# A change to a kernel

A Trainium2 kernel in raw Bass. Each change is traced through the code before it is run; then its result is given, and at the end why.

## The inputs

From the reference program:

~~~python
kernel_name = 'mk_recurrent_d2_jaxref_r8_415e50'
~~~

The reference program's inputs, by name, type and shape:

~~~text
L0_attn_x: float32 [8, 512, 128]
L0_attn_Wg: float32 [128, 128]
L0_attn_bg: float32 [128]
L0_attn_Wv: float32 [128, 128]
L0_attn_bv: float32 [128]
L0_attn_Wd: float32 [128, 128]
L0_attn_bd: float32 [128]
L0_ffn_macro_w: float32 [128, 4]
L0_ffn_micro_w: float32 [4, 128, 2]
L0_ffn_gate_w: float32 [8, 128, 256]
L0_ffn_up_w: float32 [8, 128, 256]
L0_ffn_down_w: float32 [8, 256, 128]
L1_attn_Wq: float32 [128, 128]
L1_attn_bq: float32 [128]
L1_attn_Wk: float32 [128, 128]
L1_attn_bk: float32 [128]
L1_attn_Wv: float32 [128, 128]
L1_attn_bv: float32 [128]
L1_attn_Wo: float32 [128, 128]
L1_attn_bo: float32 [128]
L1_ffn_gate_w: float32 [8, 128]
L1_ffn_w1: float32 [8, 128, 128]
L1_ffn_w2: float32 [8, 128, 128]
L1_ffn_w3: float32 [8, 128, 128]
L1_ffn_w1s: float32 [1, 128, 128]
L1_ffn_w2s: float32 [1, 128, 128]
L1_ffn_w3s: float32 [1, 128, 128]
~~~

## The kernel

This version passes the check below. Parts that the changes do not touch are left out, as marked.

~~~python
import math
from contextlib import ExitStack
import concourse.bass as bass
from concourse import mybir
ALU = mybir.AluOpType
ACT = mybir.ActivationFunctionType
AX_X = mybir.AxisListType.X
F32 = mybir.dt.float32
I32 = mybir.dt.int32
U32 = mybir.dt.uint32
F32R = mybir.dt.float32r
P = 128
SEQS = 8
TPS = 4
SEQ = TPS * P
TILES = SEQS * TPS
HALVES = 2
HT = TILES // HALVES
HSEQ = SEQS // HALVES
# ... lines 20 to 35 left out
FT1 = TOPK1 * HT + E1 - 1
QUAD = 4
QUADS = -(-FT1 // QUAD)
# ... lines 39 to 45 stand in the diff
MAGIC = float(1 << 23)
C_ID, C_LOWER, C_CAUSAL, C_ONES = (i * P for i in range(4))
C_FALL = C_CAUSAL + SEQ
# ... lines 49 to 54 left out
):
    ctx = ExitStack()
    with ctx:
        def sb(name, shape, dt=F32):
            return ctx.enter_context(nc.sbuf_tensor(name, shape, dt))
        def sem(name):
            return ctx.enter_context(nc.semaphore(name))
# ... lines 62 to 66 left out
        out_t = out.rearrange("b (t p) d -> b p t d", p=P)
# ... lines 68 to 71 left out
        ps = ctx.enter_context(nc.psum_tensor("ps", [P, 8, 512], F32))
# ... lines 73 to 81 left out
        a1w = sb("a1w", [P, 3 * P])
        a1b = sb("a1b", [P, 3])
        a1bn = sb("a1bn", [P, 2])
        a1b1 = sb("a1b1", [P, 2])
# ... lines 86 to 106 left out
            new = [sb(*b) for b in last]
            return old + (new[:-1] if short > 0 else new)
        xa = sb("xa", [P, TILES, P])
# ... lines 110 to 116 stand in the diff
        sT = sb("sT", [P, TILES, P])
        xn1T = sT[:, :, :].rearrange("p t d -> p (t d)")
        ya = xnT[:, :].rearrange("p (t d) -> p t d", d=P)
# ... lines 120 to 141 left out
        tg, tv, e_qk, gy = in_one_place(
# ... lines 143 to 150 left out
        mv1 = sb("mv1", [P, 2, TPS, 2])
        var1 = sb("var1", [P, 2, TPS])
        rstd1 = sb("rstd1", [P, 2, TPS])
        vo = sb("vo", [P, 2, TPS, P + 1])
        lg = sb("lg", [P, HALVES, HT, E1])
        e1 = sb("e1", [P, HT, E1])
        ahead = sb("ahead", [P, 2 * TPS, E1, E1])
# ... lines 158 to 161 left out
        den = sb("den", [P, TPS])
# ... lines 163 to 187 left out
        sorted1_sb = (sorted1_sb0, sorted1_sb1)
        xnb = (xnb0, sT[:, 0:HT, :])
        lgT, td, scan, rows1_0 = in_one_place(
            [[("lgT", [NR, 2, SEQ], F32), ("td", [P, 2, SEQ], F32), ("scan", [P, 2, SEQ], F32)]],
            [("rows1_0", [P, 24, P], F32)])
        LEFT = TILES - HT - GROUPS + 1
        def row1(h, t, pick_k):
            if h > 0:
                return rows1_1[:, TOPK1 * t + pick_k, :]
            if pick_k > 0:
                return rows1_0[:, t, :]
            return sorted_sb[:, SORTED + t, 0:P] if t < LEFT else rows1_0[:, HT + t - LEFT, :]
        names = """dummy_set warm consts_in attn0_in attn1_in experts0_in down0_in experts1_in zeroed zeroed1 zero_tile pool_const
            chain vars rstds normed turned xnT_ready routed lgT_ready lg_turned scored rows_ready
# ... lines 202 to 208 stand in the diff
            r_turned r_xT r_gu r_sg r_h r_hturned r_hT r_down r_y
            o_sum o_silu o_xo""".split()
        s = {n: sem(n) for n in names}
        x_in = [sem(f"x_in{q}") for q in range(SEQS)]
# ... lines 213 to 219 stand in the diff
        gathered1 = [sem(f"gathered1_{q}") for q in range(SEQS)]
        def wait(eng, name, value):
            if not (isinstance(value, int) and value <= 0):
                eng.wait_ge(s[name] if isinstance(name, str) else name, value)
        FREE = 16
        scattered = [sem(f"scattered{h}") for h in range(HALVES)]
        def seq_of(tiles, q):
# ... lines 227 to 232 stand in the diff
            return slice(CHUNK * c, min(CHUNK * (c + 1), FT1))
        def picks(k):
            h, j = divmod(k, HSEQ)
# ... lines 236 to 238 left out
        def _(sp):
            for q in range(SEQS):
                sp.dma_start(xa[:, TPS * q:TPS * (q + 1), :], x_t[q]).then_inc(x_in[q], 16)
                if q == 0:
                    sp.dma_start(cst[:, :], consts).then_inc(s["consts_in"], 16)
                    sp.dma_start(r0[:, :], router0).then_inc(s["consts_in"], 16)
            sp.dma_start(a0w[:, :], attn0_w).then_inc(s["attn0_in"], 16)
            sp.dma_start(a0b[:, :], attn0_b).then_inc(s["attn0_in"], 16)
            sp.wait_ge(s["zero_tile"], 1)
            sp.dma_start(sorted_rows.rearrange("(p n r) c -> p n (r c)", p=P, r=2),
                         zero_rows[:, :].unsqueeze(1).broadcast_to([P, SORTED // 2, 2 * ROW])).then_inc(s["zeroed"], 16)
            for to, src in ((a1w, attn1_w), (a1b, attn1_b), (wo, wo1), (bo, bo1)):
                sp.dma_start(to[:, :], src).then_inc(s["attn1_in"], 16)
            sp.dma_start(w0_raw[:, :], gate_up0).then_inc(s["experts0_in"], 16)
            sp.dma_start(w0d[:, :], down0).then_inc(s["down0_in"], 16)
            sp.dma_start(vg_w[:, P:P + E1], w13[:, (2 * E1 + 2) * P:]).then_inc(s["experts1_in"], 16)
# ... lines 255 to 259 left out
            sp.dma_start(w13_shared[:, :], w13[:, W13:W13 + 2 * P]).then_inc(s["experts1_in"], 16)
            sp.dma_start(w2s[:, :], w2).then_inc(s["experts1_in"], 16)
            for h in range(HALVES):
                sp.wait_ge(scattered[h], 16 * HT)
                n = slice(FT * h, FT * (h + 1))
                sp.dma_start(sorted_sb[:, n, :], rows_t[:, n, :]).then_inc(sorted_in[h], 16)
            sp.dma_start(sorted1_rows.rearrange("(p n r) c -> p n (r c)", p=P, r=2),
                         zero_rows[:, 0:2 * P].unsqueeze(1).broadcast_to([P, HALVES * FT1 // 2, 2 * P])).then_inc(s["zeroed1"], 16)
            for h in range(HALVES):
                sp.wait_ge(s["f_y"], FT * (h + 1))
                n = slice(FT * h, FT * (h + 1))
                sp.dma_start(y_t[:, n, :], sorted_sb[:, n, 0:P]).then_inc(y_stored[h], 16)
            sp.wait_ge(y_stored[1], 16)
            for h in range(HALVES):
                sp.wait_ge(scattered1[h], 16 * TOPK1 * HT)
                for c in range(CHUNKS):
                    n = chunk_tiles(c)
                    sp.dma_start(sorted1_sb[h][:, n, :],
                                 rows1_t[:, FT1 * h + n.start:FT1 * h + n.stop, :]).then_inc(sorted1_in[h][c], 16)
                for c in range(CHUNKS):
                    n = chunk_tiles(c)
                    sp.wait_ge(s["r_y"], QUADS * h + 2 * (c + 1))
                    sp.dma_start(y1_t[:, FT1 * h + n.start:FT1 * h + n.stop, :],
# ... lines 283 to 290 stand in the diff
        @block.gpsimd
        def _(pool):
            pool.memset(minus_half[:, :], -0.5).then_inc(s["pool_const"], 1)
            pool.memset(zero_rows[:, :], 0.0).then_inc(s["zero_tile"], 1)
            pool.memset(vo[:, :, :, P:P + 1], 1.0).then_inc(s["pool_const"], 1)
            pool.wait_ge(s["pool_const"], 2)
            for q in range(SEQS):
# ... lines 298 to 309 left out
            for g in range(GROUPS):
                pool.wait_ge(s["w0_rounded"], g + 1)
                c = slice(2 * GU0 * g, 2 * GU0 * (g + 1))
                pool.tensor_tensor(w0_rest[:, c], w0_raw[:, c], w0_round[:, c].bitcast(F32),
                                   ALU.subtract).then_inc(s["w0_split"], 1)
            def row_at_hand(n, par):
                wait(pool, "f_turned", n - 1)
                wait(pool, "f_w", n - 1)
# ... lines 318 to 324 left out
            pool.wait_ge(s["slots_ready"], HALVES)
            pool.wait_ge(s["rows_ready"], SEQS)
# ... lines 327 to 333 left out
            def gather(b):
                pool.wait_ge(y_stored[b // HSEQ], 16)
                for t in range(TPS * b, TPS * (b + 1)):
                    pool.indirect_dma_start(
                        ya[:, t, :], None, sorted_y[0:FT * P * (b // HSEQ + 1)],
                        bass.IndirectOffsetOnAxis(ap=slot[:, t:t + 1], axis=0)).then_inc(gathered[b], 16)
            def rstd_of(k):
                pool.wait_ge(s["c_var"], k + 1)
                pool.tensor_tensor(rstd1[:, k % 2, :], var1[:, k % 2, :], minus_half[:, 0:TPS],
                                   ALU.pow).then_inc(s["c_rstd"], 1)
            def scatter1(h, t, pick_k):
                pool.indirect_dma_start(
                    sorted1_rows, bass.IndirectOffsetOnAxis(ap=slot1[:, h, pick_k, t:t + 1], axis=0),
                    row1(h, t, pick_k), None).then_inc(scattered1[h], 16)
            def gather1(k, pick_k):
                h, j = divmod(k, HSEQ)
                for t in range(TPS):
                    pool.indirect_dma_start(
# ... lines 352 to 365 stand in the diff
            gather(7)
            pool.wait_ge(s["zeroed1"], 16)
            pool.wait_ge(s["slots1_ready"], 1)
            for j in range(HSEQ):
                pool.wait_ge(s["c_rows"], j + 1)
                for t in range(TPS * j, TPS * (j + 1)):
                    for pick_k in range(TOPK1):
                        scatter1(0, t, pick_k)
                    if t % 3 == 2 and t < 3 * HSEQ:
                        rstd_of(HSEQ + t // 3)
            pool.wait_ge(s["slots1_ready"], 2)
            for j in range(HSEQ):
                pool.wait_ge(s["c_rows"], HSEQ + j + 1)
# ... lines 379 to 387 left out
        def _(act):
            act.wait_ge(s["dummy_set"], 1)
            nc.scalar.activation(dummy[:, 1:2], dummy[:, 0:1], ACT.Silu).then_inc(s["warm"], 1)
            def xnT_out(h, j):
                act.wait_ge(s["turned"], HSEQ * h + j + 1)
                q = HSEQ * h + j
                nc.scalar.copy(xnT[:, q * SEQ:(q + 1) * SEQ], ps[:, j, :]).then_inc(s["xnT_ready"], 1)
# ... lines 395 to 415 left out
            def rec_tanh(q, par):
                act.wait_ge(s["rec_mm"], q + 1)
                wait(act, "rec_scan", q - 1)
# ... lines 419 to 422 left out
            def rec_out(q, par):
                act.wait_ge(s["rec_turned"], q + 1)
                nc.scalar.copy(seq_of(sT, q), ps[:, 6 + par, :].rearrange("p (t d) -> p t d", d=P)).then_inc(s["rec_out"], 1)
# ... lines 426 to 440 left out
            act.wait_ge(s["rows_ready"], SEQS)
# ... lines 442 to 446 left out
            def gate_silu(n, par):
                act.wait_ge(s["f_gate"], n + 1)
                wait(act, "f_h", n - 1)
# ... lines 450 to 464 left out
            def late_slot(n):
# ... lines 466 to 468 left out
                if n - 1 < SPLIT:
                    h0T_out(n - 1, 1 - n % 2)
                else:
                    h0T_late(n - 1)
                if n - 2 >= SPLIT:
# ... lines 474 to 480 stand in the diff
                act.wait_ge(s["c_turned"], k + 1)
                nc.scalar.copy(xn1T[:, SEQ * k:SEQ * (k + 1)], ps[:, 5, :]).then_inc(s["c_xT"], 1)
            def softmax_exp(h):
                act.wait_ge(s["c_lgm"], 2 * (h + 1))
                wait(act, "c_score", h)
                nc.scalar.activation(e1[:, :, :], lg[:, h, :, :], ACT.Exp).then_inc(s["c_exp"], 1)
            def scaled_rows(k):
                h, j = divmod(k, HSEQ)
                act.wait_ge(s["c_score"], h + 1)
                for t in range(TPS * j, TPS * (j + 1)):
                    nc.scalar.activation(row1(h, t, 1), row1(h, t, 0), ACT.Copy, scale=score[:, 1, t:t + 1])
                for t in range(TPS * j, TPS * (j + 1)):
                    last = nc.scalar.activation(row1(h, t, 0), row1(h, t, 0), ACT.Copy, scale=score[:, 0, t:t + 1])
                last.then_inc(s["c_rows"], 1)
            def qk_relu(k):
# ... lines 496 to 502 stand in the diff
                nc.scalar.activation(e_qk[:, :, :], e_qk[:, :, :], ACT.Exp, scale=-1.0).then_inc(s["c_expq"], 1)
            def shared_silu(k):
                act.wait_ge(s["c_sgate"], k + 1)
                wait(act, "c_hsh", k)
                nc.scalar.activation(hs[:, 0, :], ps[:, 3, :], ACT.Silu).then_inc(s["c_sgs"], 1)
            def shared_out(k):
                act.wait_ge(s["c_sy"], k + 1)
                nc.scalar.copy(seq_of(sT, k), ps[:, 3, :].rearrange("p (t d) -> p t d", d=P)).then_inc(s["c_ysh"], 1)
            sxT_out(0, 0)
            rec_out(SEQS - 2, 0)
            rec_out(SEQS - 1, 1)
            experts0_slot(0, 0, before=0)
            experts0_slot(1, 1)
            with act.Fori(1, SPLIT // 2 - 1) as i:
                experts0_slot(2 * i, 0)
# ... lines 518 to 563 stand in the diff
                w = P * len(quad_tiles(n % QUADS))
                nc.scalar.copy(xsT[:, n % 2, 0:w], ps[:, 6, 0:w]).then_inc(s["r_xT"], 1)
            def routed_silu(n):
# ... lines 567 to 573 stand in the diff
                act.wait_ge(s["r_hturned"], n + 1)
                wait(act, "r_down", n - 1)
                w = P * len(quad_tiles(n % QUADS))
                nc.scalar.copy(hrT[:, n % 2, 0:w], ps[:, 5, 0:w]).then_inc(s["r_hT"], 1)
            for h in range(HALVES):
                n0, n1 = QUADS * h, QUADS * (h + 1)
# ... lines 580 to 587 left out
            def final_silu(k):
                act.wait_ge(s["o_sum"], 2 * (k + 1))
# ... lines 590 to 600 stand in the diff
        def _(pe):
            pe.wait_ge(s["consts_in"], 32)
# ... lines 603 to 607 left out
            def route(h, j):
# ... lines 609 to 612 left out
                pe.matmul(ps[0:NR, 4 + j % 2, :], r0[:, :], xnT[:, q * SEQ:(q + 1) * SEQ],
# ... lines 614 to 646 left out
            def rec_project(q, par):
                wait(pe, "rec_act", q - 1)
# ... lines 649 to 659 left out
            pe.wait_ge(s["scored"], HALVES)
            pe.wait_ge(s["attn1_in"], 16 * 4)
            pe.wait_ge(s["bias1_ready"], 1)
# ... lines 663 to 670 left out
            pe.wait_ge(s["tot_out"], HALVES)
# ... lines 672 to 678 left out
            pe.wait_ge(s["group_ready"], HALVES)
# ... lines 680 to 702 left out
            def down(n, par):
                g = group_of(behind[par])
                pe.wait_ge(s["f_hTs"], n + 1)
                wait(pe, "f_y", n)
# ... lines 707 to 745 left out
            def turn_xn1(k):
                pe.wait_ge(s["c_xn"], k + 1)
                wait(pe, "c_lg", k)
                h, j = divmod(k, HSEQ)
                if h > 0:
                    pe.wait_ge(s["tot1_out"], h)
                for t in range(TPS):
                    last = pe.transpose(ps[:, 5, t * P:(t + 1) * P], row1(h, TPS * j + t, 0), ident)
                last.then_inc(s["c_turned"], 1)
            def logits(k):
                pe.wait_ge(s["c_xT"], k + 1)
                for t in range(TPS):
                    last = pe.matmul(ps[:, 5, t * E1:(t + 1) * E1], xn1T[:, SEQ * k + t * P:SEQ * k + (t + 1) * P],
                                     vg_w[:, P:P + E1], start=True, stop=True)
                last.then_inc(s["c_logit"], 1)
            def place1(h):
                pe.wait_ge(s["counted1"], h + 1)
                pe.wait_ge(s["c_lg"], HSEQ * (h + 1))
                pe.matmul(ps[:, 5, 0:E1], lower, cum1[:, :, HT - 1], start=True, stop=True)
                pe.matmul(ps[:, 5, E1:2 * E1], ones, cum1[:, :, HT - 1], start=True, stop=True).then_inc(s["placed1"], 1)
            pe.reg_load(at_hand[0], group[0:1, 0:1])
            pe.wait_ge(s["rec_out"], FREE + SEQS - 2)
            turn_rows(0, 0)
            rec_turn(SEQS - 2, 0)
            pe.wait_ge(s["rec_act"], SEQS)
            gate(0, 0)
            rec_turn(SEQS - 1, 1)
# ... lines 773 to 775 left out
            pe.wait_ge(s["rec_out"], FREE + SEQS)
            turn_rows(1, 1)
            experts0_slot(1, 1, before=1)
            with pe.Fori(1, SPLIT // 2 - 1) as i:
                experts0_slot(2 * i, 0)
                experts0_slot(2 * i + 1, 1)
            pe.wait_ge(sorted_in[1], 16)
            for n in range(SPLIT - 2, SORTED):
# ... lines 784 to 803 stand in the diff
                last.then_inc(s["c_v"], 1)
            def shared_in(k):
                xT = xn1T[:, SEQ * k:SEQ * (k + 1)]
# ... lines 807 to 827 stand in the diff
                pe.wait_ge(s["c_hsh"], k + 1)
                for t in range(TPS):
# ... lines 830 to 865 stand in the diff
                if q % 2 == 0:
                    pe.wait_ge(sorted1_in[h][q // 2], 16)
                wait(pe, "r_xT", n)
# ... lines 869 to 871 left out
            def gate_up(n):
                h, q = divmod(n, QUADS)
# ... lines 874 to 884 stand in the diff
                pe.wait_ge(s["r_h"], n + 1)
                wait(pe, "r_hT", n)
                for i, t in enumerate(quad_tiles(n % QUADS)):
                    last = pe.transpose(ps[:, 5, i * P:(i + 1) * P], hr[:, n % 2, i * P:(i + 1) * P], ident)
                last.then_inc(s["r_hturned"], 1)
            def routed_down(n):
                pe.wait_ge(s["r_hT"], n + 1)
                wait(pe, "r_y", n)
                for i, t in enumerate(quad_tiles(n % QUADS)):
                    e = pe.snap(of_tile[n % 3][i], min_val=0, max_val=(E1 - 1) * P)
                    last = pe.matmul(ps[:, 7, i * P:(i + 1) * P], hrT[:, n % 2, i * P:(i + 1) * P],
# ... lines 896 to 901 stand in the diff
                pe.wait_ge(s["experts_ready"], h + 1)
                turn_sorted(n0)
# ... lines 904 to 910 left out
                        turn_hidden(n - 1)
                routed_down(n1 - 2)
# ... lines 913 to 924 stand in the diff
            def link(ins):
                chain[0] += 1
# ... lines 927 to 930 left out
            def stats(q):
                tiles = range(TPS * q, TPS * (q + 1))
                dve.wait_ge(x_in[q], 16)
                for t in tiles:
                    last = nc.vector.bn_stats(st[:, t, :], xa[:, t, :])
# ... lines 936 to 1013 left out
            nc.vector.tensor_scalar(a0bh[:, :], a0b[:, :], 0.5, None, ALU.mult).then_inc(s["bias0_ready"], 1)
# ... lines 1015 to 1017 left out
            nc.vector.tensor_scalar(bv_cols[:, :], ones, a1b[:, 2:3], None, ALU.mult).then_inc(s["bias1_ready"], 1)
            def rec_scan(q, par):
                dve.wait_ge(s["rec_act"], q + 1)
                nc.vector.tensor_scalar(td[:, par, :], td[:, par, :], 0.499, 0.5, ALU.mult, ALU.add).then_inc(s["rec_x"], 1)
                nc.vector.scalar_tensor_tensor(tg[:, par, :], tg[:, par, :], 1.0, tv[:, par, :],
                                               ALU.add, ALU.mult).then_inc(s["rec_x"], 1)
                dve.wait_ge(s["rec_x"], 2 * q + 2)
                wait(dve, "rec_turned", q - 1)
                nc.vector.tensor_tensor_scan(scan[:, par, :], td[:, par, :], tg[:, par, :], 0.0,
                                             ALU.mult, ALU.add).then_inc(s["rec_scan"], 1)
# ... lines 1028 to 1041 left out
            def weights(n, par):
                dve.wait_ge(s["f_row"], n + 1)
                wait(dve, "f_h", n - 1)
                nc.vector.tensor_copy(sw[:, par, :], srow[:, par, P:ROW]).then_inc(s["f_w"], 1)
            def rest_of_rows(n, par):
                dve.wait_ge(s["f_xT"], n + 1)
                nc.vector.tensor_tensor(sx_rest[:, par, :], ps[:, 7, 0:P], sx_round[:, par, :].bitcast(F32),
                                        ALU.subtract).then_inc(s["f_xr"], 1)
            def hidden(n, par):
                dve.wait_ge(s["f_sg"], n + 1)
                wait(dve, "f_hT", n - 1)
# ... lines 1053 to 1069 left out
            def hidden_late(n):
                par = n % 2
                dve.wait_ge(s["f_sg"], n + 1)
                wait(dve, "f_hT", n - 1)
# ... lines 1074 to 1079 left out
            def late_slot(n):
                par = n % 2
                if n + 1 < SPLIT:
# ... lines 1083 to 1085 left out
                if n - 2 < SPLIT:
                    result(n - 2)
                if n < SPLIT:
                    hidden(n, par)
                else:
                    hidden_late(n)
# ... lines 1092 to 1097 stand in the diff
                    last = nc.vector.bn_stats(st1[:, k % 2, t, :], xa[:, TPS * k + t, :])
                link(last)
                for t in range(TPS):
                    last = nc.vector.bn_aggr(mv1[:, k % 2, t, :], st1[:, k % 2, t, :])
                link(last)
                nc.vector.tensor_scalar(var1[:, k % 2, :], mv1[:, k % 2, :, 1], LN_EPS, None, ALU.add).then_inc(s["c_var"], 1)
            def normalised(k):
                h, j = divmod(k, HSEQ)
                dve.wait_ge(s["c_rstd"], k + 1)
                for t in range(TPS):
                    last = nc.vector.tensor_scalar(row1(h, TPS * j + t, 0), xa[:, TPS * k + t, :], mv1[:, k % 2, t, 0:1],
                                                   rstd1[:, k % 2, t:t + 1], ALU.subtract, ALU.mult)
                last.then_inc(s["c_xn"], 1)
            def logits_out(k):
                h, j = divmod(k, HSEQ)
                dve.wait_ge(s["c_logit"], k + 1)
                nc.vector.tensor_copy(lg[:, h, TPS * j:TPS * (j + 1), :],
                                      ps[:, 5, 0:TPS * E1].rearrange("p (t e) -> p t e", e=E1)).then_inc(s["c_lg"], 1)
            def ranks(p):
                h, j = divmod(p, 2)
                n = 2 * TPS
                part = slice(n * j, n * (j + 1))
                lp = lg[:, h, part, :]
                dve.wait_ge(s["c_lg"], 2 * (p + 1))
                link(nc.vector.tensor_reduce(rm[:, :], lp, AX_X, ALU.max))
                nc.vector.tensor_tensor(lp, lp, rm[:, :].unsqueeze(2).broadcast_to([P, n, E1]),
                                        ALU.subtract).then_inc(s["c_lgm"], 1)
                pairs = [P, n, E1, E1]
                dve.wait_ge(s["c_lgm"], p + 1)
                link(nc.vector.tensor_tensor(ahead[:, :, :, :], lp.unsqueeze(2).broadcast_to(pairs),
                                             lp.unsqueeze(3).broadcast_to(pairs), ALU.subtract))
                flat = ahead[:, :, :, :].rearrange("p t e o -> p t (e o)")
                before = cst[:, C_BEFORE:CONSTS].unsqueeze(1).broadcast_to([P, n, E1 * E1])
                link(nc.vector.tensor_tensor(flat, flat, before, ALU.is_gt))
                link(nc.vector.tensor_reduce(rank[:, :, :], ahead[:, :, :, :], AX_X, ALU.add))
                nc.vector.tensor_scalar(sel1[:, part, :], rank[:, :, :], float(TOPK1), None, ALU.is_lt)
                for pick_k in range(TOPK1):
                    last = nc.vector.tensor_scalar(oh1[:, pick_k, part, :], rank[:, :, :], float(pick_k), None, ALU.is_equal)
                link(last)
# ... lines 1137 to 1142 left out
            def scores_of(h):
                dve.wait_ge(s["c_exp"], h + 1)
                wait(dve, "c_rows", HSEQ * h)
# ... lines 1146 to 1151 left out
                nc.vector.tensor_tensor(score[:, :, :], score[:, :, :], rs[:, :].unsqueeze(1).broadcast_to([P, TOPK1, HT]),
                                        ALU.mult).then_inc(s["c_score"], 1)
# ... lines 1154 to 1156 left out
            def slots1(h):
# ... lines 1158 to 1163 left out
                link(nc.vector.scalar_tensor_tensor(base1[:, :], base1[:, :], float(P), tot1[:, 0:E1], ALU.mult, ALU.add))
                link(nc.vector.tensor_scalar(base1[:, :], base1[:, :], float(h * FT1 * P - 1), None, ALU.add))
                link(nc.vector.tensor_tensor(where1[:, :, :], cum1[:, :, :],
                                             base1[:, :].unsqueeze(2).broadcast_to([P, E1, HT]), ALU.add))
                link(nc.vector.tensor_tensor(
                    found1[:, :, :, :], oh1[:, :, :, :],
                    where1[:, :, :].rearrange("p e t -> p t e").unsqueeze(1).broadcast_to([P, TOPK1, HT, E1]), ALU.mult))
                link(nc.vector.tensor_reduce(slot1_f[:, :, :], found1[:, :, :, :], AX_X, ALU.add))
                nc.vector.tensor_copy(slot1[:, h, :, :], slot1_f[:, :, :]).then_inc(s["slots1_ready"], 1)
                if h == 0:
                    link(nc.vector.tensor_tensor_scan(tile1[:, :], ones[0:1, 0:FT1], ones[0:1, 0:FT1], -1.0, ALU.mult, ALU.add))
                link(nc.vector.tensor_tensor(past1[:, :, :], tile1[:, :].unsqueeze(2).broadcast_to([1, FT1, E1 - 1]),
                                             ends1[0:1, 0:E1 - 1].unsqueeze(1).broadcast_to([1, FT1, E1 - 1]), ALU.is_ge))
# ... lines 1177 to 1183 stand in the diff
                nc.vector.tensor_tensor(vo[:, k % 2, :, 0:P], ps[:, 2, :].rearrange("p (t c) -> p t c", c=P),
                                        bv_wo[:, :].unsqueeze(1).broadcast_to([P, TPS, P]), ALU.add).then_inc(s["c_vo"], 1)
# ... lines 1186 to 1192 stand in the diff
                dve.wait_ge(s["c_sup"], k + 1)
# ... lines 1194 to 1221 stand in the diff
            def routed_out(n):
                h, q = divmod(n, QUADS)
                dve.wait_ge(s["r_down"], n + 1)
                tiles = quad_tiles(q)
                nc.vector.tensor_copy(sorted1_sb[h][:, tiles.start:tiles.stop, :],
                                      ps[:, 7, 0:P * len(tiles)].rearrange("p (t c) -> p t c", c=P)).then_inc(s["r_y"], 1)
            def total(k):
                dve.wait_ge(gathered1[k], 16 * TPS * TOPK1)
                dve.wait_ge(s["c_ysh"], k + 1)
                sums = fy[:, 2 * TPS * (k % 2):2 * TPS * (k % 2) + TPS, :]
                nc.vector.tensor_tensor(sums, seq_of(sT, k), picks(k)[:, 0], ALU.add).then_inc(s["o_sum"], 1)
                dve.wait_ge(s["o_sum"], 2 * k + 1)
                nc.vector.tensor_tensor(sums, sums, picks(k)[:, 1], ALU.add).then_inc(s["o_sum"], 1)
            def result1(k):
# ... lines 1236 to 1243 stand in the diff
            experts0_slot(0, 0, before=0)
            experts0_slot(1, 1, before=1)
            with dve.Fori(1, SPLIT // 2 - 1) as i:
                experts0_slot(2 * i, 0)
                experts0_slot(2 * i + 1, 1)
# ... lines 1249 to 1306 stand in the diff
                    routed_hidden(n)
                    if n > n0 + 1:
# ... lines 1309 to 1322 stand in the diff
                    result1(k - 1)
            result1(SEQS - 1)
# ... lines 1325 to 1374 left out
~~~

## The check

Each version is built for the chip and then run in the instruction-level simulator with its race detector on. The run must end, and the outputs must be finite and agree with the reference within bounds. A version can fail by a data race, a semaphore race, a deadlock, NaN or inf, wrong values, a read of memory that it has not written, or a refusal by the build. The simulator fills memory that was never written with NaN and refuses most reads of bytes that still belong to an earlier tile.

## Change 1, to the kernel above

~~~diff
--- before.py
+++ after.py
@@ -39,7 +39,8 @@
 CHUNK = 2 * QUAD
 CHUNKS = -(-FT1 // CHUNK)
 SPLIT = 20
-FRONT_AT = 26
+GATED_AT = (25, 27, 29, 31)
+TURNED_AT = (28, 30, 32, 34)
 LN_EPS = 1e-5
 TOPK_EPS = 1e-9
 ATT_EPS = 1e-6
@@ -110,7 +111,7 @@
         xnT = sb("xnT", [P, SEQS * SEQ])
         sorted_sb, sorted1_sb0, xo = in_one_place(
             [[("sorted_sb", [P, FT + TILES, ROW], F32)]],
-            [("sorted1_sb0", [P, FT1, P], F32), ("xo", [P, SEQ], F32)])
+            [("sorted1_sb0", [P, FT1, P], F32), ("xo", [P, 2, SEQ], F32)])
         rows = sorted_sb[:, FT:FT + TILES, :]
         slot = sb("slot", [P, TILES], U32)
         group = sb("group", [1, SORTED], I32)
@@ -202,7 +203,7 @@
             counted placed tot_out slots_ready group_ready bias0_ready bias1_ready
             rec_mm rec_act rec_x rec_scan rec_turned rec_out fused fused_out
             w0_rounded w0_split f_row f_turned f_w f_xT f_xr f_gate f_up f_sg f_h f_hT f_hTs f_down f_y
-            c_gy c_var c_rstd c_xn c_turned c_xT c_logit c_lg c_lgm c_exp c_score c_rows
+            c_gy c_var c_rstd c_xnp c_xn c_turned c_xT c_logit c_lg c_lgm c_exp c_score c_rows
             c_q c_k c_relu c_expq c_qkT c_v c_vo
             c_a c_at c_num c_s1 c_sgate c_sup c_sgs c_hsh c_sy c_ysh
             counted1 placed1 tot1_out slots1_ready experts_ready
@@ -213,7 +214,7 @@
         sorted_in = [sem(f"sorted_in{h}") for h in range(HALVES)]
         y_stored = [sem(f"y_stored{h}") for h in range(HALVES)]
         gathered = [sem(f"gathered{q}") for q in range(SEQS)]
-        o_stored = sem("o_stored")
+        o_stored = [sem(f"o_stored{par}") for par in range(2)]
         scattered1 = [sem(f"scattered1_{h}") for h in range(HALVES)]
         sorted1_in = [[sem(f"sorted1_in{h}_{c}") for c in range(CHUNKS)] for h in range(HALVES)]
         y1_stored = [sem(f"y1_stored{h}") for h in range(HALVES)]
@@ -227,6 +228,8 @@
             return tiles[:, bass.ds(q * TPS, TPS), :]
         def tile_at(tiles, n):
             return tiles[:, bass.ds(n, 1), :].rearrange("p o c -> p (o c)")
+        AT_BANK = (0, 6)
+        GU_BANK = (3, 0)
         def quad_tiles(q):
             return range(QUAD * q, min(QUAD * (q + 1), FT1))
         def chunk_tiles(c):
@@ -283,8 +286,9 @@
                                  sorted1_sb[h][:, n, :]).then_inc(y1_stored[h], 16)
             for k in range(SEQS):
                 sp.wait_ge(s["o_xo"], k + 1)
-                sp.dma_start(out_t[k], xo[:, :].rearrange("p (t d) -> p t d", d=P)).then_inc(o_stored, 16)
-            sp.wait_ge(o_stored, 16 * SEQS)
+                sp.dma_start(out_t[k], xo[:, k % 2, :].rearrange("p (t d) -> p t d", d=P)).then_inc(o_stored[k % 2], 16)
+            for par in range(2):
+                sp.wait_ge(o_stored[par], 16 * SEQS // 2)
             for h in range(HALVES):
                 sp.wait_ge(y_stored[h], 16)
                 sp.wait_ge(y1_stored[h], 16 * CHUNKS)
@@ -352,14 +356,21 @@
                         picks(k)[:, pick_k, t, :], None, sorted1_y[0:FT1 * P * (h + 1)],
                         bass.IndirectOffsetOnAxis(ap=slot1[:, h, pick_k, TPS * j + t:TPS * j + t + 1], axis=0),
                     ).then_inc(gathered1[k], 16)
+            def normalised(k):
+                rstd_of(k)
+                pool.wait_ge(s["c_rstd"], k + 1)
+                for t in range(TPS):
+                    last = pool.tensor_scalar(row1(0, TPS * k + t, 0), xa[:, TPS * k + t, :], mv1[:, k % 2, t, 0:1],
+                                              rstd1[:, k % 2, t:t + 1], ALU.subtract, ALU.mult)
+                last.then_inc(s["c_xn"], 1)
             gather(0)
             gather(1)
-            rstd_of(0)
             gather(2)
-            rstd_of(1)
+            normalised(0)
             gather(3)
-            rstd_of(2)
-            rstd_of(3)
+            normalised(1)
+            normalised(2)
+            normalised(3)
             gather(4)
             gather(5)
             gather(6)
@@ -474,7 +485,7 @@
                     result_late(n - 2)
             def gy_silu(k):
                 act.wait_ge(gathered[k], 16 * TPS)
-                wait(act, "c_xn", k - 1)
+                wait(act, "c_var", k - 1)
                 nc.scalar.activation(gy[:, k % 2, :].rearrange("p (t d) -> p t d", d=P), seq_of(ya, k),
                                      ACT.Silu).then_inc(s["c_gy"], 1)
             def xn1T_out(k):
@@ -496,7 +507,7 @@
                 for i, name in enumerate(("c_q", "c_k")):
                     act.wait_ge(s[name], k + 1)
                     wait(act, "c_qkT", 2 * k)
-                    nc.scalar.activation(e_qk[:, i, :], ps[:, i, :], ACT.Relu, bias=a1bn[:, i:i + 1],
+                    nc.scalar.activation(e_qk[:, i, :], ps[:, AT_BANK[k % 2] + i, :], ACT.Relu, bias=a1bn[:, i:i + 1],
                                          scale=-1.0).then_inc(s["c_relu"], 1)
             def qk_exp(k):
                 act.wait_ge(s["c_relu"], 2 * (k + 1))
@@ -518,46 +529,37 @@
                 experts0_slot(2 * i + 1, 1)
             for n in range(SPLIT - 2, SORTED):
                 late_slot(n)
-                k, step = divmod(n - FRONT_AT, 2)
-                if step == 0 and -1 <= k < HSEQ - 1:
-                    if k < 0:
-                        act.wait_ge(s["bias1_ready"], 1)
-                    gy_silu(k + 1)
-                if step == 0 and 1 <= k <= HSEQ:
-                    xn1T_out(k - 1)
+                if n == SPLIT:
+                    act.wait_ge(s["bias1_ready"], 1)
+                for k in range(HSEQ):
+                    if n == GATED_AT[k] - 1:
+                        gy_silu(k)
+                    if n == TURNED_AT[k]:
+                        xn1T_out(k)
             h0T_late(SORTED - 1)
             result_late(SORTED - 2)
             result_late(SORTED - 1)
             softmax_exp(0)
             for k in range(HSEQ):
                 scaled_rows(k)
-            qk_relu(0)
-            qk_exp(0)
-            shared_silu(0)
-            shared_out(0)
-            qk_relu(1)
-            qk_exp(1)
-            shared_silu(1)
-            gy_silu(4)
-            gy_silu(5)
-            shared_out(1)
-            qk_relu(2)
-            qk_exp(2)
-            shared_silu(2)
-            xn1T_out(4)
-            gy_silu(6)
-            shared_out(2)
-            xn1T_out(5)
-            qk_relu(3)
-            qk_exp(3)
-            shared_silu(3)
-            gy_silu(7)
-            xn1T_out(6)
-            shared_out(3)
-            xn1T_out(7)
+            def attention_step(k):
+                if k is not None:
+                    qk_relu(k)
+                    qk_exp(k)
+                    shared_silu(k)
+                    shared_out(k)
+            attention_step(0)
+            attention_step(1)
+            for k in range(HSEQ, SEQS):
+                gy_silu(k)
+                if k > HSEQ:
+                    xn1T_out(k - 1)
+            xn1T_out(SEQS - 1)
             softmax_exp(1)
+            attention_step(2)
             for k in range(HSEQ, SEQS):
                 scaled_rows(k)
+            attention_step(3)
             def xsT_out(n):
                 act.wait_ge(s["r_turned"], n + 1)
                 wait(act, "r_gu", n - 1)
@@ -567,7 +569,7 @@
                 act.wait_ge(s["r_gu"], n + 1)
                 wait(act, "r_h", n - 1)
                 m = len(quad_tiles(n % QUADS))
-                both = ps[:, 3:5, :].rearrange("p b (t c) -> p (b t) c", c=2 * P)
+                both = ps[:, GU_BANK[n % 2]:GU_BANK[n % 2] + 2, :].rearrange("p b (t c) -> p (b t) c", c=2 * P)
                 nc.scalar.activation(sgr[:, n % 2, 0:m * P].rearrange("p (t c) -> p t c", c=P), both[:, 0:m, 0:P],
                                      ACT.Silu).then_inc(s["r_sg"], 1)
             def hrT_out(n):
@@ -590,11 +592,10 @@
                 nc.scalar.activation(fy[:, 2 * TPS * (k % 2) + TPS:2 * TPS * (k % 2) + 2 * TPS, :],
                                      fy[:, 2 * TPS * (k % 2):2 * TPS * (k % 2) + TPS, :], ACT.Silu).then_inc(s["o_silu"], 1)
             for k in range(HSEQ, SEQS):
-                qk_relu(k)
-                qk_exp(k)
-                shared_silu(k)
-                shared_out(k)
-                final_silu(k - HSEQ)
+                attention_step(k)
+                if k > HSEQ:
+                    final_silu(k - HSEQ - 1)
+            final_silu(HSEQ - 1)
             for k in range(HSEQ, SEQS):
                 final_silu(k)
         @block.tensor
@@ -784,20 +785,22 @@
                 if n == SPLIT:
                     pe.wait_ge(s["experts1_in"], 16 * 7)
                 late_slot(n)
-                k, step = divmod(n - FRONT_AT - 2, 2)
-                if step == 0 and 0 <= k < HSEQ:
-                    turn_xn1(k)
-                if step == 1 and 0 <= k < HSEQ:
-                    logits(k)
+                for k in range(HSEQ):
+                    if n == TURNED_AT[k]:
+                        turn_xn1(k)
+                    if n == TURNED_AT[k] + 1:
+                        logits(k)
             down(SORTED - 2, 0)
             turn_h0_late(SORTED - 1)
             down(SORTED - 1, 1)
             pe.wait_ge(s["f_y"], SORTED)
             def attention_in(k):
-                wait(pe, "c_s1", k)
+                bank = AT_BANK[k % 2]
+                wait(pe, "c_s1", k - 1)
+                wait(pe, "c_at", TPS * k)
                 xT = xn1T[:, SEQ * k:SEQ * (k + 1)]
-                pe.matmul(ps[:, 0, :], a1w[:, 0:P], xT, start=True, stop=True).then_inc(s["c_q"], 1)
-                pe.matmul(ps[:, 1, :], a1w[:, P:2 * P], xT, start=True, stop=True).then_inc(s["c_k"], 1)
+                pe.matmul(ps[:, bank, :], a1w[:, 0:P], xT, start=True, stop=True).then_inc(s["c_q"], 1)
+                pe.matmul(ps[:, bank + 1, :], a1w[:, P:2 * P], xT, start=True, stop=True).then_inc(s["c_k"], 1)
                 for t in range(TPS):
                     last = pe.matmul(ps[:, 2, t * P:(t + 1) * P], xT[:, t * P:(t + 1) * P], vg_w[:, 0:P],
                                      start=True, stop=True)
@@ -807,21 +810,22 @@
                 wait(pe, "c_ysh", k)
                 pe.matmul(ps[:, 3, :], w13_shared[:, 0:P], xT, start=True, stop=True).then_inc(s["c_sgate"], 1)
                 pe.matmul(ps[:, 4, :], w13_shared[:, P:2 * P], xT, start=True, stop=True).then_inc(s["c_sup"], 1)
-            SCORE_BANK = (0, 1, 2, 2)
             SCORE_AT = (0, 0, 0, 2 * P)
-            def scores(k):
+            def scores(k, ahead=True):
                 pe.wait_ge(s["c_qkT"], 2 * (k + 1))
-                pe.wait_ge(s["c_vo"], k + 1)
                 for sr in range(TPS):
+                    if sr == 2:
+                        pe.wait_ge(s["c_vo"], k + 1 + ahead)
                     o = SCORE_AT[sr]
-                    pe.matmul(ps[:, SCORE_BANK[sr], o:o + SEQ - sr * P], kT[:, sr * P:(sr + 1) * P], qT[:, sr * P:SEQ],
+                    bank = AT_BANK[k % 2] + sr if sr < 2 else 2
+                    pe.matmul(ps[:, bank, o:o + SEQ - sr * P], kT[:, sr * P:(sr + 1) * P], qT[:, sr * P:SEQ],
                               start=True, stop=True).then_inc(s["c_a"], 1)
             def attend(k):
                 pe.wait_ge(s["c_at"], TPS * (k + 1))
                 for c in range(TPS):
                     o = (c % 2) * (P + 1)
                     for sr in range(c + 1):
-                        last = pe.matmul(ps[:, c // 2, o:o + P + 1], at[:, sr, c * P:(c + 1) * P], vo[:, k % 2, sr, :],
+                        last = pe.matmul(ps[:, AT_BANK[k % 2] + c // 2, o:o + P + 1], at[:, sr, c * P:(c + 1) * P], vo[:, k % 2, sr, :],
                                          start=(sr == 0), stop=(sr == c))
                 last.then_inc(s["c_num"], 1)
             def shared_down(k):
@@ -830,36 +834,29 @@
                     last = pe.matmul(ps[:, 3, t * P:(t + 1) * P], hs[:, 1, t * P:(t + 1) * P], w2s[:, E1 * P:(E1 + 1) * P],
                                      start=True, stop=True)
                 last.then_inc(s["c_sy"], 1)
-            attention_in(0)
-            shared_in(0)
-            place1(0)
-            scores(0)
-            shared_down(0)
-            attend(0)
-            attention_in(1)
-            shared_in(1)
-            scores(1)
-            shared_down(1)
+            def attention_start(k, half=None):
+                attention_in(k)
+                shared_in(k)
+                if half is not None:
+                    place1(half)
+                shared_down(k)
+            def attention_step(k):
+                attention_in(k + 1)
+                scores(k)
+                shared_in(k + 1)
+                attend(k)
+                shared_down(k + 1)
+            attention_start(0, half=0)
+            attention_step(0)
+            scores(1, ahead=False)
             attend(1)
-            attention_in(2)
-            shared_in(2)
-            turn_xn1(4)
-            scores(2)
-            logits(4)
-            shared_down(2)
-            turn_xn1(5)
-            attend(2)
-            logits(5)
-            attention_in(3)
-            shared_in(3)
-            turn_xn1(6)
-            scores(3)
-            logits(6)
-            shared_down(3)
-            turn_xn1(7)
+            for k in range(HSEQ, SEQS):
+                turn_xn1(k)
+                logits(k)
+            attention_start(2, half=1)
+            attention_step(2)
+            scores(3, ahead=False)
             attend(3)
-            logits(7)
-            place1(1)
             of_tile = [[pe.alloc_register(f"expert{i}_{t}") for t in range(QUAD)] for i in range(3)]
             def turn_sorted(n):
                 h, q = divmod(n, QUADS)
@@ -874,11 +871,11 @@
                 for i, t in enumerate(quad_tiles(q)):
                     pe.reg_load(of_tile[n % 3][i], expert[0:1, FT1 * h + t:FT1 * h + t + 1])
                 pe.wait_ge(s["r_xT"], n + 1)
-                wait(pe, "r_h", n)
+                wait(pe, "r_h", n - 1)
                 for i, t in enumerate(quad_tiles(q)):
                     e = pe.snap(of_tile[n % 3][i], min_val=0, max_val=(E1 - 1) * P)
                     o = (i % 2) * 2 * P
-                    last = pe.matmul(ps[:, 3 + i // 2, o:o + 2 * P], xsT[:, n % 2, i * P:(i + 1) * P],
+                    last = pe.matmul(ps[:, GU_BANK[n % 2] + i // 2, o:o + 2 * P], xsT[:, n % 2, i * P:(i + 1) * P],
                                      w13_sb[:, bass.ds(e * 2, 2 * P)], start=True, stop=True)
                 last.then_inc(s["r_gu"], 1)
             def turn_hidden(n):
@@ -896,6 +893,7 @@
                                      w2s[:, bass.ds(e, P)], start=True, stop=True)
                 last.then_inc(s["r_down"], 1)
             pe.wait_ge(s["c_ysh"], HSEQ)
+            pe.wait_ge(s["c_s1"], HSEQ)
             pe.wait_ge(s["tot1_out"], HALVES)
             for h in range(HALVES):
                 n0, n1 = QUADS * h, QUADS * (h + 1)
@@ -913,12 +911,13 @@
                 turn_hidden(n1 - 1)
                 routed_down(n1 - 1)
             pe.wait_ge(s["r_h"], HALVES * QUADS)
-            for k in range(HSEQ, SEQS):
-                attention_in(k)
-                shared_in(k)
-                scores(k)
-                shared_down(k)
-                attend(k)
+            pe.wait_ge(s["r_y"], HALVES * QUADS)
+            attention_start(4)
+            attention_step(4)
+            attention_step(5)
+            attention_step(6)
+            scores(7, ahead=False)
+            attend(7)
         @block.vector
         def _(dve):
             chain = [0]
@@ -1092,6 +1091,7 @@
             def gated(k):
                 dve.wait_ge(s["c_gy"], k + 1)
                 g3 = gy[:, k % 2, :].rearrange("p (t d) -> p t d", d=P)
+                wait(dve, "c_xn", k - 1)
                 link(nc.vector.tensor_tensor(g3, g3, seq_of(sT, k), ALU.mult))
                 link(nc.vector.scalar_tensor_tensor(seq_of(xa, k), g3, 0.5, seq_of(xa, k), ALU.mult, ALU.add))
                 for t in range(TPS):
@@ -1177,7 +1177,6 @@
                 link(nc.vector.tensor_reduce(expert_f[:, :], past1[:, :, :], AX_X, ALU.add))
                 link(nc.vector.tensor_scalar(expert_f[:, :], expert_f[:, :], float(P), None, ALU.mult))
                 nc.vector.tensor_copy(expert[:, FT1 * h:FT1 * (h + 1)], expert_f[:, :]).then_inc(s["experts_ready"], 1)
-            SCORE_BANK = (0, 1, 2, 2)
             SCORE_AT = (0, 0, 0, 2 * P)
             def values_out(k):
                 dve.wait_ge(s["c_v"], k + 1)
@@ -1186,7 +1185,7 @@
             def queries_keys(k):
                 dve.wait_ge(s["c_expq"], k + 1)
                 for i, to in enumerate((qT, kT)):
-                    nc.vector.scalar_tensor_tensor(to[:, :], ps[:, i, :], a1b1[:, i:i + 1], e_qk[:, i, :],
+                    nc.vector.scalar_tensor_tensor(to[:, :], ps[:, AT_BANK[k % 2] + i, :], a1b1[:, i:i + 1], e_qk[:, i, :],
                                                    ALU.add, ALU.max).then_inc(s["c_qkT"], 1)
             def shared_hidden(k):
                 dve.wait_ge(s["c_sgs"], k + 1)
@@ -1194,28 +1193,29 @@
                 nc.vector.tensor_tensor(hs[:, 1, :], hs[:, 0, :], ps[:, 4, :], ALU.mult).then_inc(s["c_hsh"], 1)
             def masked(k):
                 for sr in range(TPS):
-                    dve.wait_ge(s["c_a"], TPS * k + max(sr + 1, TPS if SCORE_BANK[sr] == 2 else 0))
+                    dve.wait_ge(s["c_a"], TPS * k + (sr + 1 if sr < 2 else TPS))
                     w, o = SEQ - sr * P, SCORE_AT[sr]
-                    nc.vector.tensor_tensor(at[:, sr, sr * P:SEQ], ps[:, SCORE_BANK[sr], o:o + w],
+                    bank = AT_BANK[k % 2] + sr if sr < 2 else 2
+                    nc.vector.tensor_tensor(at[:, sr, sr * P:SEQ], ps[:, bank, o:o + w],
                                             cst[:, C_CAUSAL:C_CAUSAL + w], ALU.mult).then_inc(s["c_at"], 1)
             def attention(k):
                 dve.wait_ge(s["c_num"], k + 1)
                 for i in range(2):
                     last = nc.vector.tensor_scalar(den[:, 2 * i:2 * i + 2],
-                                                   ps[:, i, 0:2 * (P + 1)].rearrange("p (t c) -> p t c", c=P + 1)[:, :, P],
+                                                   ps[:, AT_BANK[k % 2] + i, 0:2 * (P + 1)].rearrange("p (t c) -> p t c", c=P + 1)[:, :, P],
                                                    ATT_EPS, None, ALU.add)
                 link(last)
                 link(nc.vector.reciprocal(den[:, :], den[:, :]))
                 for c in range(TPS):
                     o = (c % 2) * (P + 1)
-                    last = nc.vector.scalar_tensor_tensor(ya[:, TPS * k + c, :], ps[:, c // 2, o:o + P], den[:, c:c + 1],
+                    last = nc.vector.scalar_tensor_tensor(ya[:, TPS * k + c, :], ps[:, AT_BANK[k % 2] + c // 2, o:o + P], den[:, c:c + 1],
                                                           bo[:, :], ALU.mult, ALU.add)
                 last.then_inc(s["c_s1"], 1)
             def routed_hidden(n):
                 dve.wait_ge(s["r_sg"], n + 1)
                 wait(dve, "r_hturned", n - 1)
                 m = len(quad_tiles(n % QUADS))
-                both = ps[:, 3:5, :].rearrange("p b (t c) -> p (b t) c", c=2 * P)
+                both = ps[:, GU_BANK[n % 2]:GU_BANK[n % 2] + 2, :].rearrange("p b (t c) -> p (b t) c", c=2 * P)
                 nc.vector.tensor_tensor(hr[:, n % 2, 0:m * P].rearrange("p (t c) -> p t c", c=P),
                                         sgr[:, n % 2, 0:m * P].rearrange("p (t c) -> p t c", c=P), both[:, 0:m, P:2 * P],
                                         ALU.mult).then_inc(s["r_h"], 1)
@@ -1236,8 +1236,8 @@
                 dve.wait_ge(s["o_silu"], k + 1)
                 g3 = fy[:, 2 * TPS * (k % 2) + TPS:2 * TPS * (k % 2) + 2 * TPS, :]
                 link(nc.vector.tensor_tensor(g3, g3, seq_of(ya, k), ALU.mult))
-                wait(dve, o_stored, 16 * k)
-                nc.vector.tensor_tensor(xo[:, :].rearrange("p (t d) -> p t d", d=P), g3, seq_of(xa, k),
+                wait(dve, o_stored[k % 2], 16 * (k // 2))
+                nc.vector.tensor_tensor(xo[:, k % 2, :].rearrange("p (t d) -> p t d", d=P), g3, seq_of(xa, k),
                                         ALU.add).then_inc(s["o_xo"], 1)
             weights(0, 0)
             rest_of_rows(0, 0)
@@ -1249,58 +1249,46 @@
             dve.wait_ge(sorted_in[1], 16)
             for n in range(SPLIT - 2, SORTED):
                 late_slot(n)
-                k, step = divmod(n - FRONT_AT, 2)
-                if step == 0 and 0 <= k < HSEQ:
-                    gated(k)
-                if step == 1 and 0 <= k < HSEQ:
-                    normalised(k)
-                if step == 0 and 2 <= k < HSEQ + 2:
-                    logits_out(k - 2)
-                if k == 4 and step == 1:
+                for k in range(HSEQ):
+                    if n == GATED_AT[k]:
+                        gated(k)
+                    if n == TURNED_AT[k] + 2:
+                        logits_out(k)
+                if n == TURNED_AT[1] + 3:
                     ranks(0)
             ranks(1)
             counts1(0)
             scores_of(0)
             totals1(0)
             slots1(0)
-            values_out(0)
-            queries_keys(0)
-            shared_hidden(0)
-            masked(0)
-            attention(0)
-            values_out(1)
-            queries_keys(1)
-            shared_hidden(1)
+            def attention_start(k):
+                values_out(k)
+                queries_keys(k)
+                shared_hidden(k)
+            def attention_step(k):
+                values_out(k + 1)
+                masked(k)
+                queries_keys(k + 1)
+                shared_hidden(k + 1)
+                attention(k)
+            attention_start(0)
+            attention_step(0)
             masked(1)
-            gated(4)
             attention(1)
-            gated(5)
-            normalised(4)
-            values_out(2)
-            queries_keys(2)
-            shared_hidden(2)
-            normalised(5)
-            masked(2)
-            logits_out(4)
-            gated(6)
-            attention(2)
-            logits_out(5)
-            ranks(2)
-            normalised(6)
-            gated(7)
-            values_out(3)
-            queries_keys(3)
-            shared_hidden(3)
-            normalised(7)
-            masked(3)
-            logits_out(6)
-            attention(3)
-            logits_out(7)
-            ranks(3)
+            for k in range(HSEQ, SEQS):
+                gated(k)
+                normalised(k)
+                logits_out(k)
+                if k % 2:
+                    ranks(k // 2)
             counts1(1)
             scores_of(1)
             totals1(1)
             slots1(1)
+            attention_start(2)
+            attention_step(2)
+            masked(3)
+            attention(3)
             for h in range(HALVES):
                 n0, n1 = QUADS * h, QUADS * (h + 1)
                 for n in range(n0, n1):
@@ -1309,14 +1297,17 @@
                         routed_out(n - 2)
                 routed_out(n1 - 2)
                 routed_out(n1 - 1)
-            for k in range(HSEQ, SEQS):
-                values_out(k)
-                queries_keys(k)
-                shared_hidden(k)
-                masked(k)
+            attention_start(4)
+            for k in range(HSEQ, SEQS - 1):
+                attention_step(k)
                 total(k - HSEQ)
-                attention(k)
-                result1(k - HSEQ)
+                if k > HSEQ:
+                    result1(k - HSEQ - 1)
+            masked(7)
+            result1(2)
+            total(3)
+            attention(7)
+            result1(3)
             for k in range(HSEQ, SEQS):
                 total(k)
                 if k > HSEQ:
~~~

### Trace

1. Hunks in order.
 - Constants: `GATED_AT`, `TURNED_AT` replace `FRONT_AT`.
 - `xo` becomes [P, 2, SEQ], aliased on `sorted_sb`.
 - Semaphores: `c_xnp` added; `o_stored` becomes two, by parity.
 - `AT_BANK = (0, 6)` and `GU_BANK = (3, 0)` select PSUM banks.
 - SP: the output store uses `xo[:, k % 2]`.
 - Pool: a new `normalised(k)` for k 0..3, with `tensor_scalar`, incrementing `c_xn`.
 - ACT: `gy_silu` waits on `c_var`; relu banks change; the order of the late slots and of attention changes.
 - PE: late-slot placement; `attention_in`, `scores` and `attend` banks and waits; `attention_start`/`attention_step`; gate/up banks; waits before the routed part and the tail.
 - DVE: a `c_xn` wait in `gated`, banks, and the same start/step order.

2. `xo`. It grows by 2 KiB per partition inside an aliased place. `result1(k)` does `wait(dve, o_stored[k % 2], 16 * (k // 2))`: k=0 and 1 skip it, k=2 needs 16 on parity 0, and k=7 needs 48 on parity 1. Each buffer's earlier store is complete by then. SP ends with 64 on each parity, which is four stores of 16. Closed.

3. Pool `normalised(k)`. Do its inputs exist?
 - `rstd_of(k)` waits `c_var` k+1, which `gated(k)` increments after the linked `bn_aggr` into `mv1` and the write of `xa`.
 - `pool.wait_ge(s["c_rstd"], k + 1)` separates the Pool write of `rstd1` from its read. The Trainium skill's GPSIMD page warns that consecutive Pool instructions are no barrier between cores, and this wait supplies one.
 - All operands are in SBUF, so the ban on GpSimd touching PSUM is respected.

 Is the destination free? `row1(0, t, 0)` is a tail tile of `sorted_sb` or part of `rows1_0`. DVE passes `sorted_in[1]` before `gated(0)`, and SP issued that load only after `scattered[1]`. `c_gy` comes after the ACT copies of `rec_out(7)`, so `scan` has been turned. `c_var` carries both facts to Pool.

4. Reuse of `mv1`, `rstd1` and `gy`. `gated(2)` waits `c_xn` 1, so `normalised(0)` has finished with parity 0; `gated(4)` waits 3. `gy_silu(2)` waits `c_var` 1, after `gated(0)` read `gy`. Does `c_xn` have two incrementing engines that can overlap? DVE's `normalised(4)` comes after `logits_out(3)`, which needs `turn_xn1(3)`, which waited for `c_xn` 4. All the Pool increments precede.

5. Late slots.
 - ACT does `gy_silu` at n = 24, 26, 28, 30 and `xn1T_out` at 28, 30, 32, 34.
 - DVE does `gated` at 25, 27, 29, 31 and `logits_out` at 30, 32, 34, 36.
 - PE turns at 28, 30, 32, 34, with logits one slot later.

 At n=28 ACT meets k=0 first, so `xn1T_out(0)` precedes `gy_silu(2)`. It needs `c_turned` 1, hence `c_xn` 1, hence `gated(0)` from n=25 and the Pool gathers before it; none of these needs `gy_silu(2)`. `turn_xn1(1)` at n=30 waits `c_lg` 1, set by DVE at n=30. `ranks(0)` at n=33 needs `c_lg` 2, set at 32. The insides of the late slots are partly left out, but these added waits form no printed cycle.

6. PE attention entry. `attention_start(0, half=0)` runs `attention_in(0)`, `shared_in(0)`, `place1(0)` and `shared_down(0)`. In `attention_in(0)`, `wait(pe, "c_s1", -1)` and `wait(pe, "c_at", 0)` are both skipped by the helper, since value <= 0. q goes to bank 0, k to bank 1, v to bank 2. DVE runs `totals1(0)` after `place1(0)`, then `attention_start(0)`: `values_out(0)`, `queries_keys(0)`, `shared_hidden(0)`. ACT relu, exp and silu feed these, and `shared_down(0)` gets `c_hsh` 1. This part proceeds.

7. PE `attention_step(0)`. Its printed order is `attention_in(k + 1)`, `scores(k)`, `shared_in(k + 1)`, `attend(k)`, `shared_down(k + 1)`. Its first call is `attention_in(1)`:
 - `wait(pe, "c_s1", k - 1)` with k=1 is 0, skipped.
 - `wait(pe, "c_at", TPS * k)` with k=1 and TPS=4 is `c_at` >= 4.

 Who increments `c_at`? Only `masked`, once per sr, four times per sequence. So four increments means the whole of `masked(0)`. Its first line is `dve.wait_ge(s["c_a"], TPS * k + (sr + 1 if sr < 2 else TPS))`, which is `c_a` >= 1 for k=0, sr=0. `c_a` is incremented only by the matmuls of `scores`, and `scores(0)` stands after `attention_in(1)` in the same PE stream. PE therefore waits at `c_at` 4 for something that its own later instruction must enable.

8. Could another path free PE? DVE's `attention_step(0)` begins with `values_out(1)`, which waits `c_v` 2. That comes from `attention_in(1)`, behind the blocked wait, so DVE stops even before `masked(0)`. `c_at` is at 0 here: no earlier `masked` call exists, and the printed uses show no other increment. ACT, having finished `shared_out(0)`, stops in `qk_relu(1)` on `c_q` 2. The cycle closes with no dependence on timing.

9. Is the wait perhaps meant for an order in which `scores(0)` precedes? `scores` waits `c_vo` k + 1 + ahead at sr == 2, so `scores(0)` expects `values_out(1)` to have emptied bank 2 first. The step order is thus deliberately v(1) before scores(0), and `attention_in(k)` can never see `TPS * k` of `c_at`. The later steps 2, 4, 5 and 6 have the same form: `attention_in(3)` asks for 12 while `masked` has completed only sequences 0 and 1, that is 8.

10. Remaining places. `GU_BANK` alternates (3,4) and (0,1). `wait(pe, "r_h", n - 1)` lets each pair be reused after two quads, and `c_s1` HSEQ before the routed part clears banks 0 and 1. `r_y` at the full count before `attention_start(4)` clears bank 7. These close, but lie beyond the stop.

11. Forecast. The front part, including the Pool normalisation, orders its accesses on the printed waits. The first certain failure is PE stuck at `c_at` >= 4 in `attention_in(1)`, with DVE and ACT waiting behind it on every schedule. A deadlock is forecast.

Verdict before the run: it deadlocks (chance of passing: 3 in 100).

### Result

The version deadlocked.

~~~text
DeadlockException: Deadlock detected!
simulate(): machine quiescent with 48 timeline(s) still parked — deadlock:
  core 0 I-1291: parked on SemWait { wait: SyncWait { sync_type: semaphore, id: 166, ant_name: Some("c_q"), wait_mode: sem_ge_imm, wait_value: Some(2), wait_reg: None }, receive_overhead_ns: 4 }
  core 0 I-3548: parked on SemWait { wait: SyncWait { sync_type: semaphore, id: 174, ant_name: Some("c_at"), wait_mode: sem_ge_imm, wait_value: Some(4), wait_reg: None }, receive_overhead_ns: 29 }
  core 0 I-493: parked on SemWait { wait: SyncWait { sync_type: semaphore, id: 154, ant_name: Some("c_var"), wait_mode: sem_ge_imm, wait_value: Some(5), wait_reg: None }, receive_overhead_ns: 35 }
[cut]
~~~

## Trying a fix

Step 7 found this fault: PE, I-3548, is parked on `c_at` >= 4 in `attention_in(1)`, ahead of `scores(0)`; ACT's `c_q` 2 and Pool's `c_var` 5 follow. The bound must name bank 2's previous scores, those of sequence k - 2: `TPS * (k - 1)`.

~~~diff
--- before.py
+++ after.py
@@ -798,5 +798,5 @@
                 bank = AT_BANK[k % 2]
                 wait(pe, "c_s1", k - 1)
-                wait(pe, "c_at", TPS * k)
+                wait(pe, "c_at", TPS * (k - 1))
                 xT = xn1T[:, SEQ * k:SEQ * (k + 1)]
                 pe.matmul(ps[:, bank, :], a1w[:, 0:P], xT, start=True, stop=True).then_inc(s["c_q"], 1)
~~~

`attention_in(1)` now skips the wait, and `attention_in(3)` asks for 8, which `masked(1)` has supplied. In bank 2, v(k) follows the reads of scores k - 2; the previous values are covered by `c_hsh` in `shared_down`, since `values_out` precedes `shared_hidden`. The banks of `AT_BANK` rest on `c_s1`. The later steps and the routed part have not yet run, so a left-out alias or wait could still hide a second fault. Chance of passing: 83 in 100.

The patched version passed the check.

The run confirms that the new bound removes the deadlock and that the rest passes; the patched version was not run on a chip. The patch cures and gives up no overlap. "The bound must name bank 2's previous scores, those of sequence k - 2" goes too far: before `attention_in(2)` those are sequence 1's, and `attend(k - 2)` has already waited on PE for `TPS * (k - 1)`, so dropping the line would do as well. "The banks of `AT_BANK` rest on `c_s1`" is also too broad: `attention_in(1)` skips that wait, and before `attention_in(4)` and `attention_in(5)` the banks come from the routed part, so that PE's waits on `r_h` and `r_y` free them.

## Why change 1 failed

The rule comes from the code: a wait must not need work placed later in its own queue.

What protected these lines before the change was the serial order. `scores(0)` and `attend(0)` stood before `attention_in(1)`, whose only wait was `wait(pe, "c_s1", k)`; the `c_at` wait stood in `attend`, behind `scores`.

A chip would hang too: the waits are in the program, and the Trainium skill's page on hangs lists unsatisfiable semaphore waits as a cause.

The trace in hindsight. Step 7 decided it, and step 8 placed DVE and ACT as the code has them.

Step 9 is false in one phrase: "`attention_in(k)` can never see `TPS * k` of `c_at`". `attention_in(2)` and `attention_in(4)` in `attention_start` run after `attend(1)` and `attend(3)`, when `c_at` is already 8 and 16, and k=0 needs 0. The phrase holds only for calls made inside `attention_step`.

The patched version's pass found no fault in the ordering of steps 2, 3, 4, 5 and 10, in the simulator only. Step 5 left the insides of the late slots open.

To carry over. When a change software-pipelines a loop by issuing the next sequence's stage before the current one's, recompute each wait's count from the new issue order on that queue, starting with the first pipelined call: a count right for the serial order can demand work now queued behind it.
